# A change to a kernel

A Trainium2 kernel in Tile for eight cores. Each change is traced through the code before it is run; then its result is given, and at the end why.

## The inputs

From the reference program:

~~~python
kernel_name = 'mk_macaron_d1_jaxref_r8_61f9f3'
~~~

The reference program's inputs, by name, type and shape, before any split over the cores:

~~~text
L0_attn_hidden_states: bfloat16 [16, 256, 256]
L0_attn_W_in: bfloat16 [256, 1064]
L0_attn_conv_w: bfloat16 [544, 4]
L0_attn_conv_b: bfloat16 [544]
L0_attn_A_log: bfloat16 [8]
L0_attn_D_skip: bfloat16 [8]
L0_attn_dt_bias: bfloat16 [8]
L0_attn_norm_w: bfloat16 [512]
L0_attn_W_out: bfloat16 [512, 256]
L0_ffn_Wg: bfloat16 [2, 256]
L0_ffn_W0a: bfloat16 [512, 256]
L0_ffn_b0a: bfloat16 [512]
L0_ffn_W0b: bfloat16 [256, 512]
L0_ffn_b0b: bfloat16 [256]
L0_ffn_W1a: bfloat16 [512, 256]
L0_ffn_b1a: bfloat16 [512]
L0_ffn_W1b: bfloat16 [256, 512]
L0_ffn_b1b: bfloat16 [256]
~~~

## The kernel

This version passes the check below.

~~~python
from concourse import bass, mybir
from concourse.libnrt import PhysicalAddress, get_dma_mask_from_physical, logical_to_physical_core_id
BF = mybir.dt.bfloat16
F32 = mybir.dt.float32
ALU = mybir.AluOpType
ACT = mybir.ActivationFunctionType
P = 128
D = 256
F = 512
H = 8
NS = 16
NT = 4
EPS = 1e-5
N_WARM = 6
ORDERED = {mybir.EngineType.PE, mybir.EngineType.Activation, mybir.EngineType.DVE, mybir.EngineType.Pool}
def input_shard_spec():
    return {"L0_attn_hidden_states": (("core_a", "core_b", "hbm"), None, None)}
def row(ap):
    return ap.rearrange("(o n) -> o n", o=1)
def kernel(tc, ins, outs):
    nc = tc.nc
    x_d = ins["L0_attn_hidden_states"][:, :, :].rearrange("b (c p) d -> b p c d", p=P)
    out_d = outs[0]
    PS = bass.MemoryType.PSUM
    with (
        tc.tile_pool(name="const", bufs=1) as cp,
        tc.tile_pool(name="work", bufs=1) as wp,
        tc.tile_pool(name="tmp", bufs=4) as tp,
        tc.tile_pool(name="psA", bufs=5, space=PS) as psA,
        tc.tile_pool(name="psF", bufs=1, space=PS) as psF,
        tc.tile_pool(name="psT", bufs=2, space=PS) as psT,
        tc.manual_schedule(engines=ORDERED),
    ):
        def load(name, ap, shape, eng=nc.sync, dt=BF):
            t = cp.tile(shape, dt, name=name)
            eng.dma_start(out=t[:], in_=ap)
            return t
        g = lambda n: ins["L0_ffn_" + n]
        a = lambda n: ins["L0_attn_" + n]
        onesq = cp.tile([P, P], BF, name="onesq")
        nc.vector.memset(onesq[:], 1.0)
        ones5 = cp.tile([P, H, 64], BF, name="ones5")
        nc.vector.memset(ones5[:], 1.0)
        ident = cp.tile([P, P], BF, name="ident")
        nc.gpsimd.affine_select(out=ident[:], in_=onesq[:], compare_op=ALU.is_equal, fill=0.0, base=0, pattern=[[-1, P]], channel_multiplier=1)
        wa_n, wb_n = [None, None], [None, None]
        xs_in = [load("x0", x_d[0], [P, 2, D]), None]
        wa_n[0] = load("w0a", g("W0a")[:, :].rearrange("(f p) h -> p f h", p=P), [P, 4, D])
        xs_in[1] = load("x1", x_d[1], [P, 2, D])
        wa_n[1] = load("w1a", g("W1a")[:, :].rearrange("(f p) h -> p f h", p=P), [P, 4, D])
        xt = [xs_in[i // 2][:, i % 2, :] for i in range(NT)]
        wb_n[0] = load("w0b", g("W0b")[:, :].rearrange("(k p) f -> p k f", p=P), [P, 2, F])
        wb_n[1] = load("w1b", g("W1b")[:, :].rearrange("(k p) f -> p k f", p=P), [P, 2, F])
        cols = cp.tile([8, P], BF, name="cols")
        nc.gpsimd.dma_start(out=cols[0:4, :], in_=g("b0a")[:].rearrange("(f p) -> f p", p=P))
        nc.gpsimd.dma_start(out=cols[4:8, :], in_=g("b1a")[:].rearrange("(f p) -> f p", p=P))
        tri = cp.tile([P, P], BF, name="tri")
        nc.gpsimd.affine_select(out=tri[:], in_=onesq[:], compare_op=ALU.is_ge, fill=0.0, base=0, pattern=[[1, P]], channel_multiplier=-1)
        usl = cp.tile([P, P], BF, name="usl")
        nc.gpsimd.affine_select(out=usl[:], in_=onesq[:], compare_op=ALU.is_gt, fill=0.0, base=0, pattern=[[-1, P]], channel_multiplier=1)
        cols2 = cp.tile([8, P], BF, name="cols2")
        nc.gpsimd.dma_start(out=cols2[0:4, :], in_=g("Wg")[:, :].rearrange("e (k p) -> (e k) p", p=P))
        nc.gpsimd.dma_start(out=cols2[4:8, :], in_=a("norm_w")[:].rearrange("(f p) -> f p", p=P))
        bb = cp.tile([P, 2, D], BF, name="bb")
        nc.sync.dma_start(out=bb[:, 0, :], in_=g("b0b")[:].partition_broadcast(P))
        nc.sync.dma_start(out=bb[:, 1, :], in_=g("b1b")[:].partition_broadcast(P))
        cw_b = load("cw", a("conv_w")[512:544, :].rearrange("c k -> (c k)").partition_broadcast(P), [P, 32 * 4])
        win = load("win", a("W_in")[:, :].rearrange("(k p) i -> p k i", p=P), [P, 2, 1064])
        alog = load("alog", a("A_log")[:].partition_broadcast(P), [P, H])
        dtb = load("dtb", row(a("dt_bias")[:]), [1, H])
        cvb = load("cvb", a("conv_b")[0:512].partition_broadcast(P), [P, F])
        bcb = cp.tile([112, 1], BF, name="bcb")
        nc.vector.memset(bcb[:], 0.0)
        with nc.allow_non_contiguous_dma(reason="16-entry bias columns"):
            for r in range(4):
                n = 512 + 16 * (r % 2)
                nc.sync.dma_start(out=bcb[32 * r : 32 * r + 16, :], in_=a("conv_b")[n : n + 16].rearrange("(n o) -> n o", o=1))
        dsk = load("dsk", a("D_skip")[:].partition_broadcast(P), [P, H])
        wout_n = load("wout", a("W_out")[:, :].rearrange("(f p) o -> p f o", p=P), [P, 4, D])
        act = nc.scalar.activation
        table = nc.scalar.preload_act_table_set
        table("gelu_and_others")
        warm = psF.tile([P, 512], F32, name="warm")
        def fill(n, cols=448):
            for _ in range(n):
                nc.tensor.matmul(warm[:, 0:cols], lhsT=onesq[:], rhs=ones5[:, 0 : cols // 64, :], start=True, stop=True)
        fill(N_WARM)
        avg = cp.tile([P, P], BF, name="avg")
        nc.vector.memset(avg[:], 1.0 / P)
        mhalf = cp.tile([P, 1], F32, name="mhalf")
        nc.vector.memset(mhalf[:], -0.5)
        def ln_stats(src, between=None):
            st = tp.tile([P, 6], F32, name="st")
            nc.vector.bn_stats(st[:], src)
            if between is not None:
                between()
            mv = tp.tile([P, 2], F32, name="mv", bufs=6)[:]
            nc.vector.bn_aggr(mv, st[:])
            ve = tp.tile([P, 1], F32, name="ve")
            nc.gpsimd.tensor_scalar(ve[:], mv[:, 1:2], 1.0, EPS, op0=ALU.mult, op1=ALU.add)
            rs = tp.tile([P, 1], F32, name="rs", bufs=6)
            nc.gpsimd.tensor_tensor(rs[:], ve[:], mhalf[:], op=ALU.pow)
            return mv, rs
        def ln_stats_pair(srcs, mv=None):
            st = [tp.tile([P, 6], F32, name="st") for _ in srcs]
            for t, src in zip(st, srcs):
                nc.vector.bn_stats(t[:], src)
            if mv is None:
                mv = tp.tile([P, 2, 2], F32, name="mvp", bufs=2)
            for c in range(2):
                nc.vector.bn_aggr(mv[:, c, :], st[c][:])
            ve = tp.tile([P, 2], F32, name="vep")
            nc.gpsimd.tensor_scalar(ve[:], mv[:, :, 1], 1.0, EPS, op0=ALU.mult, op1=ALU.add)
            rs = tp.tile([P, 2], F32, name="rsp")
            nc.gpsimd.tensor_tensor(rs[:], ve[:], mhalf[:].to_broadcast([P, 2]), op=ALU.pow)
            return [(mv[:, c, :], rs[:, c : c + 1]) for c in range(2)]
        def ln_norm(src, stats):
            mv, rs = stats
            xn = tp.tile([P, D], BF, name="xn", bufs=6)
            nc.vector.tensor_scalar(xn[:], src, mv[:, 0:1], rs[:, 0:1], op0=ALU.subtract, op1=ALU.mult)
            return xn
        def to_features(xn, dst):
            pt = psT.tile([P, 2, P], BF, name="xnT", tag="t")
            for k in range(2):
                nc.tensor.transpose(pt[:, k, :], xn[:, k * P : (k + 1) * P], ident[:])
            nc.scalar.copy(dst, pt[:])
        def pair_to_features(x, dst, pool, tag, copy=nc.scalar.copy):
            pt = pool.tile([P, 2, 2, P], BF, name="xnT", tag=tag)
            for j in range(2):
                for k in range(2):
                    nc.tensor.transpose(pt[:, k, j, :], x[j][:, k * P : (k + 1) * P], ident[:])
            copy(dst, pt[:].rearrange("p k j t -> p k (j t)"))
        def half(t, c, o=0):
            return t[:, :, o + c * P : o + (c + 1) * P]
        xrT = [wp.tile([P, 2, 256], BF, name=f"xrT{s}") for s in range(2)]
        mv1 = wp.tile([P, NT, 2], F32, name="mv1")
        st1 = ln_stats_pair(xt[0:2], mv1[:, 0:2, :])
        st1 += ln_stats_pair(xt[2:4], mv1[:, 2:4, :])
        cwr = cp.tile([4, F], BF, name="cwr")
        nc.gpsimd.dma_start(out=cwr[:], in_=a("conv_w")[0:512, :].rearrange("(f p) k -> f (p k)", p=P))
        xp = [wp.tile([P, 2, 260], BF, name=f"xp{s}") for s in range(2)]
        xin = [wp.tile([P, 4, 260], BF, name=f"xin{s}") for s in range(2)]
        for s in range(2):
            nc.gpsimd.memset(xp[s][:, :, 0:4], 0.0)
            nc.gpsimd.memset(xin[s][:, :, 0:4], 0.0)
        wbc = cp.tile([P, 2, 4, 64], BF, name="wbc")
        nc.gpsimd.memset(wbc[:], 0.0)
        blk = cp.tile([P, H, 64], BF, name="blk")
        nc.gpsimd.affine_select(out=blk[:], in_=ones5[:], compare_op=ALU.is_ge, fill=0.0, base=0, pattern=[[-16, H], [0, 64]], channel_multiplier=1)
        nc.gpsimd.affine_select(out=blk[:], in_=blk[:], compare_op=ALU.is_ge, fill=0.0, base=15, pattern=[[16, H], [0, 64]], channel_multiplier=-1)
        rep = cp.tile([80, H, NS], BF, name="rep")
        for r in (0, 64):
            nc.gpsimd.tensor_copy(rep[r : r + 16], ident[r : r + 16, r : r + 16].unsqueeze(1).to_broadcast([16, H, NS]))
        waT = [cp.tile([P, 2, F], BF, name=f"wa{e}T") for e in range(2)]
        wbT = [cp.tile([P, 4, D], BF, name=f"wb{e}T") for e in range(2)]
        def prep_wa(e, copies):
            for k in range(2):
                pt = psA.tile([P, F], BF, name="wt", tag="a")
                for f in range(4):
                    nc.tensor.transpose(pt[:, f * P : (f + 1) * P], wa_n[e][:, f, k * P : (k + 1) * P], ident[:])
                copies[k](waT[e][:, k, :], pt[:])
        def prep_wb(e, copy):
            for fp in range(2):
                pt = psA.tile([P, 2, D], BF, name="wt", tag="a")
                for j in range(2):
                    for k in range(2):
                        f = fp * 2 + j
                        nc.tensor.transpose(pt[:, j, k * P : (k + 1) * P], wb_n[e][:, k, f * P : (f + 1) * P], ident[:])
                copy(wbT[e][:, 2 * fp : 2 * fp + 2, :], pt[:])
        tri8 = cp.tile([P, P, H], BF, name="tri8")
        nc.scalar.copy(tri8[:], tri[:].unsqueeze(2).to_broadcast([P, P, H]))
        xT1 = [wp.tile([P, 2, 256], BF, name=f"xT1_{s}") for s in range(2)]
        xn1 = [ln_norm(xt[0], st1[0]), ln_norm(xt[1], st1[1])]
        prep_wa(0, (nc.scalar.copy, nc.vector.tensor_copy))
        prep_wa(1, (nc.vector.tensor_copy, nc.vector.tensor_copy))
        pair_to_features(xn1[0:2], xT1[0][:], psT, "t")
        def columns(src, name):
            pt = psT.tile([P, 8], BF, name="colT", tag="t")
            nc.tensor.transpose(pt[:], src[:], ident[0:8, 0:8])
            dst = cp.tile([P, 8], F32, name=name)
            nc.vector.tensor_copy(dst[:], pt[:])
            return dst
        colf = columns(cols, "colf")
        def ffn_a(xT, hT, fs=range(4), dve=(0, 2)):
            for f in fs:
                for e in range(2):
                    ph = psA.tile([P, 256], F32, name="ph", tag="a")
                    for k in range(2):
                        nc.tensor.matmul(ph[:], lhsT=waT[e][:, k, f * P : (f + 1) * P], rhs=xT[:, k, :], start=(k == 0), stop=(k == 1))
                    dst = hT[e][:, f, :]
                    if e == 0:
                        act(dst, ph[:], ACT.Gelu, bias=colf[:, f : f + 1])
                    elif f in dve:
                        nc.vector.tensor_scalar(dst, ph[:], colf[:, 4 + f : 5 + f], 0.0, op0=ALU.add, op1=ALU.max)
                    else:
                        nc.scalar.activation(dst, ph[:], ACT.Relu, bias=colf[:, 4 + f : 5 + f])
        def ffn_b_mm(hT, c, bias=None):
            po = psA.tile([P, 2, D], F32, name="po", tag="a")
            if bias is not None:
                nc.tensor.matmul(po[:], lhsT=avg[:], rhs=bias, start=True, stop=False)
            for e in range(2):
                for f in range(4):
                    start = f == 0 and bias is None
                    nc.tensor.matmul(po[:, e, :], lhsT=hT[e][:, f, c * P : (c + 1) * P], rhs=wbT[e][:, f, :], start=start, stop=(f == 3 and (bias is None or e == 1)))
            return po
        def combine(po, res, m, dst):
            y0 = tp.tile([P, D], F32, name="y0")
            nc.vector.scalar_tensor_tensor(y0[:], po[:, 0, :], m[:, 0:1], res, op0=ALU.mult, op1=ALU.add)
            nc.vector.scalar_tensor_tensor(dst, po[:, 1, :], m[:, 1:2], y0[:], op0=ALU.mult, op1=ALU.add)
        def ffn_b(res, hT, c, m, dst, bias=None):
            combine(ffn_b_mm(hT, c, bias), res, m, dst)
        def product(hT, c, e, bias):
            po = psA.tile([P, D], F32, name="po", tag="a")
            nc.tensor.matmul(po[:], lhsT=avg[:], rhs=bias[:, e, :], start=True, stop=False)
            for f in range(4):
                nc.tensor.matmul(po[:], lhsT=hT[e][:, f, c * P : (c + 1) * P], rhs=wbT[e][:, f, :], start=False, stop=(f == 3))
            return po
        def products(hT, c, between=None):
            po = [psA.tile([P, D], F32, name="po", tag="a") for _ in range(2)]
            for fs in (range(3), (3,)):
                for e in range(2):
                    for f in fs:
                        nc.tensor.matmul(po[e][:], lhsT=hT[e][:, f, c * P : (c + 1) * P], rhs=wbT[e][:, f, :], start=(f == 0), stop=(f == 3))
                    if between is not None and e == 0 and f != 3:
                        between()
            return po
        def combine_pair(po, res, m, dst, between=None):
            y0 = tp.tile([P, D], F32, name="y0")
            nc.vector.scalar_tensor_tensor(y0[:], po[0][:], m[:, 0:1], res, op0=ALU.mult, op1=ALU.add)
            if between is not None:
                between()
            nc.vector.scalar_tensor_tensor(dst, po[1][:], m[:, 1:2], y0[:], op0=ALU.mult, op1=ALU.add)
        def first_product(res, hT, c, m, bias):
            po = product(hT, c, 0, bias)
            y = tp.tile([P, D], F32, name="yact")
            act(y[:], po[:], ACT.Copy, scale=m[:, 0:1])
            y0 = tp.tile([P, D], F32, name="y0")
            nc.gpsimd.tensor_tensor(y0[:], y[:], res, op=ALU.add)
            return y0
        def add_wide(t, m, dst):
            nc.vector.scalar_tensor_tensor(dst, t[0][:], m[:, 1:2], t[1][:], op0=ALU.mult, op1=ALU.add)
        hb = cp.tile([P, D], F32, name="hb")
        bd = cp.tile([P, D], F32, name="bd")
        def residual_base(src):
            rb = tp.tile([P, D], F32, name="rb")
            nc.gpsimd.tensor_tensor(rb[:], src, hb[:], op=ALU.add)
            return rb
        def residual(rb, m, eng):
            res = tp.tile([P, D], F32, name="res")
            if eng is nc.vector:
                eng.scalar_tensor_tensor(res[:], bd[:], m[:, 0:1], rb[:], op0=ALU.mult, op1=ALU.add)
                return res
            mb = tp.tile([P, D], F32, name="mb")
            nc.gpsimd.tensor_scalar(mb[:], bd[:], m[:, 0:1], 1.0, op0=ALU.mult, op1=ALU.mult)
            nc.gpsimd.tensor_tensor(res[:], rb[:], mb[:], op=ALU.add)
            return res
        def masks(d, n=2):
            m = tp.tile([P, 2, n], F32, name="m", bufs=4)
            nc.vector.tensor_scalar(m[:, 0, :], d[:], 0.0, 0.5, op0=ALU.is_ge, op1=ALU.mult)
            nc.vector.tensor_scalar(m[:, 1, :], d[:], 0.0, 0.5, op0=ALU.is_lt, op1=ALU.mult)
            return [m[:, :, c] for c in range(n)]
        x1 = [wp.tile([P, D], F32, name=f"x1_{i}") for i in range(NT)]
        h1 = [[wp.tile([P, 4, 256], BF, name=f"h1_{s}{e}") for e in range(2)] for s in range(2)]
        xn1 += [ln_norm(xt[2], st1[2]), ln_norm(xt[3], st1[3])]
        pair_to_features(xt[0:2], xrT[0][:], psA, "a")
        pair_to_features(xt[2:4], xrT[1][:], psA, "a", nc.vector.tensor_copy)
        ffn_a(xT1[0], h1[0], (0,))
        pair_to_features(xn1[2:4], xT1[1][:], psT, "t", nc.vector.tensor_copy)
        ffn_a(xT1[0], h1[0], (1, 2, 3))
        def logits(pr, src):
            for c in range(2):
                for n in range(4):
                    e, k = divmod(n, 2)
                    nc.tensor.matmul(pr[:, c : c + 1], lhsT=src[:, k, c * P : (c + 1) * P], rhs=wgc[:, e, k : k + 1], start=(n == 0), stop=(n == 3))
        colf2 = columns(cols2, "colf2")
        wgc = cp.tile([P, 2, 2], BF, name="wgc")
        nc.gpsimd.tensor_copy(wgc[:, 0, :], colf2[:, 0:2])
        nc.gpsimd.tensor_scalar(wgc[:, 1, :], colf2[:, 2:4], -1.0, 1.0, op0=ALU.mult, op1=ALU.mult)
        ffn_a(xT1[1], h1[1], (0,), dve=())
        pcw = psT.tile([P, 4, 4], BF, name="pcw", tag="t")
        for t in range(4):
            nc.tensor.transpose(pcw[:, t, :], cwr[:].rearrange("f (p k) -> f k p", k=4)[:, t, :], ident[0:4, 0:4])
        cwc = cp.tile([P, 4, 4], F32, name="cwc")
        nc.vector.tensor_copy(cwc[:], pcw[:])
        ffn_a(xT1[1], h1[1], (1,), dve=())
        psw = psT.tile([P, 1], F32, name="psw", tag="t")
        for n in range(4):
            e, k = divmod(n, 2)
            nc.tensor.matmul(psw[:], lhsT=onesq[:], rhs=wgc[:, e, k : k + 1], start=(n == 0), stop=(n == 3))
        nsw = cp.tile([P, 1], F32, name="nsw")
        nc.vector.tensor_scalar(nsw[:], psw[:], -1.0, None, op0=ALU.mult)
        pr = psT.tile([P, NT], F32, name="pr", tag="t")
        for s in range(2):
            logits(pr[:, 2 * s : 2 * s + 2], xrT[s])
        dd = tp.tile([P, NT], F32, name="dd")
        nc.vector.scalar_tensor_tensor(dd[:], mv1[:, :, 0], nsw[:, 0:1], pr[:], op0=ALU.mult, op1=ALU.add)
        mk = masks(dd, NT)
        prep_wb(0, nc.vector.tensor_copy)
        ffn_a(xT1[1], h1[1], (2,), dve=())
        prep_wb(1, nc.vector.tensor_copy)
        bias_b = bb[:]
        aneg = cp.tile([P, H], F32, name="aneg")
        nc.vector.tensor_scalar(aneg[:], alog[:], 70.0, None, op0=ALU.min)
        cwv = cw_b[:].rearrange("p (c k) -> p k c", k=4)
        cdiag = cp.tile([P, 4, 4, P], BF, name="cdiag")
        def prep_diag(f):
            for t in range(4):
                nc.gpsimd.tensor_scalar(cdiag[:, f, t, :], ident[:], cwc[:, t, f : f + 1], 1.0, op0=ALU.mult, op1=ALU.mult)
        prep_diag(0)
        prep_diag(1)
        prep_diag(2)
        prep_diag(3)
        xn2, st2 = [], []
        def norm2(i):
            xn2.append(ln_norm(x1[i][:], st2[i]))
        ffn_b(xt[0], h1[0], 0, mk[0], x1[0][:], bias_b)
        st2.append(ln_stats(x1[0][:]))
        ffn_b(xt[1], h1[0], 1, mk[1], x1[1][:], bias_b)
        ffn_a(xT1[1], h1[1], (3,), dve=())
        table("natural_log_exp_and_others")
        act(aneg[:], aneg[:], ACT.Exp)
        st2.append(ln_stats(x1[1][:], lambda: norm2(0)))
        ffn_b(xt[2], h1[1], 0, mk[2], x1[2][:], bias_b)
        y03 = first_product(xt[3], h1[1], 1, mk[3], bias_b)
        to_features(xn2[0], half(xp[0], 0, 4))
        t3 = product(h1[1], 1, 1, bias_b), y03
        st2.append(ln_stats(x1[2][:], lambda: norm2(1)))
        to_features(xn2[1], half(xp[0], 1, 4))
        add_wide(t3, mk[3], x1[3][:])
        st2.append(ln_stats(x1[3][:]))
        norm2(2)
        for k in range(2):
            for j in range(2):
                c0 = 16 * j
                nc.gpsimd.tensor_mul(wbc[:, k, :, 32 * j : 32 * j + 16], win[:, k, 1024 + c0 : 1040 + c0].unsqueeze(1).to_broadcast([P, 4, 16]), cwv[:, :, c0 : 16 + c0])
        dskf = cp.tile([P, H], F32, name="dskf")
        nc.gpsimd.tensor_copy(dskf[:], dsk[:])
        dI = cp.tile([P, H, P], BF, name="dI")
        for h in range(H):
            nc.gpsimd.tensor_scalar(dI[:, h, :], ident[:], dskf[:, h : h + 1], 1.0, op0=ALU.mult, op1=ALU.mult)
        bcf = cp.tile([112, 1], F32, name="bcf")
        nc.gpsimd.tensor_copy(bcf[:], bcb[:])
        def tok(k, i, t=3):
            s, c = divmod(i, 2)
            o = 1 + t + c * P
            return xp[s][:, k, o : o + P]
        dt, lab = [None, None], [None, None]
        def softplus(s):
            softplus_log(s)
            softplus_dt(s)
        pdts, azs = [None, None], [None, None]
        def softplus_log(s):
            pdt = psT.tile([P, 2, H], F32, name="pdt", tag="t")[:] if s == 0 else warm[:, 480:496].rearrange("p (c h) -> p c h", c=2)
            for c in range(2):
                nc.tensor.matmul(pdt[:, c, :], lhsT=onesq[0:1, :], rhs=dtb[:], start=True, stop=False)
                for k in range(2):
                    nc.tensor.matmul(pdt[:, c, :], lhsT=tok(k, 2 * s + c), rhs=win[:, k, 1056:1064], start=False, stop=(k == 1))
            az = tp.tile([P, 2, H], F32, name="az")
            act(az[:], pdt, ACT.Abs)
            act(az[:], az[:], ACT.Exp, scale=-1.0)
            act(az[:], az[:], ACT.Ln, bias=1.0)
            pdts[s], azs[s] = pdt, az
        def softplus_dt(s):
            pdt, az = pdts[s], azs[s]
            pdts[s] = None
            dt[s] = wp.tile([P, 2, H], F32, name=f"dt{s}")
            nc.vector.scalar_tensor_tensor(dt[s][:], pdt, 0.0, az[:], op0=ALU.max, op1=ALU.add)
            la = tp.tile([P, 2, H], F32, name="la")
            nc.vector.tensor_tensor(la[:], dt[s][:], aneg[:].unsqueeze(1).to_broadcast([P, 2, H]), op=ALU.mult)
            lab[s] = wp.tile([P, 2, H], BF, name=f"lab{s}")
            nc.vector.tensor_scalar(lab[s][:], la[:], -1.0, -104.0, op0=ALU.mult, op1=ALU.max)
        E = [wp.tile([P, H, P], BF, name=f"E{i}") for i in range(NT)]
        def decay_v(i):
            V = tp.tile([P, P, H], BF, name="V", bufs=2)
            nc.vector.tensor_tensor(V[:], tri8[:], lab[i // 2][:, i % 2, :].unsqueeze(1).to_broadcast([P, P, H]), op=ALU.mult)
            return V
        def decay_e(i, V, js=(0, 1)):
            for j in js:
                pd = (psA if j == 0 else psT).tile([P, 64, H], F32, name="pd", tag="a" if j == 0 else "t")
                nc.tensor.matmul(pd[:], lhsT=usl[:], rhs=V[:, 64 * j : 64 * j + 64, :], start=True, stop=True)
                act(E[i][:, :, 64 * j : 64 * j + 64].rearrange("p h t -> p t h"), pd[:], ACT.Exp)
        w0, ecu = [None, None], [None, None]
        def decay_ends():
            pe = psT.tile([P, 2, P + H], F32, name="pe", tag="t")
            for s in range(2):
                arep = tp.tile([P, H, NS], BF, name="arep")
                nc.vector.tensor_copy(arep[:], lab[s][:, 1, :].unsqueeze(2).to_broadcast([P, H, NS]))
                nc.tensor.matmul(pe[:, s, P : P + H], lhsT=usl[:], rhs=lab[s][:, 0, :], start=True, stop=True)
                nc.tensor.matmul(pe[:, s, 0:P], lhsT=arep[:], rhs=tri[:], start=True, stop=True)
            ex = wp.tile([P, 2, P + H], F32, name="ex")
            act(ex[:], pe[:], ACT.Exp)
            for s in range(2):
                ecu[s] = ex[:, s, 0:P]
            return ex
        def decay_weights(ex):
            for s in range(2):
                w0[s] = wp.tile([P, H], F32, name=f"w0_{s}")
                nc.vector.tensor_mul(w0[s][:], ex[:, s, P : P + H], dt[s][:, 0, :])
        px = [None] * NT
        def feature_mm(s, f0, fps):
            out = []
            for fp in fps:
                p = psA.tile([P, 2, 256], F32, name="pgt", tag="a")
                for j in range(2):
                    f = f0 + 2 * fp + j
                    for k in range(2):
                        nc.tensor.matmul(p[:, j, :], lhsT=win[:, k, f * P : (f + 1) * P], rhs=xp[s][:, k, 4:260], start=(k == 0), stop=(k == 1))
                out.append(p)
            return out
        pxin = [[None, None], [None, None]]
        def xin_proj(s, fps=range(2)):
            for fp, p in zip(fps, feature_mm(s, 4, fps)):
                pxin[s][fp] = p
        def xin_evac(s, copy, fps=range(2)):
            for fp in fps:
                copy(xin[s][:, 2 * fp : 2 * fp + 2, 4:260], pxin[s][fp][:])
                pxin[s][fp] = None
        def x_proj(i, fs=range(4)):
            s, c = divmod(i, 2)
            if 0 in fs:
                px[i] = psA.tile([P, F], F32, name="px", tag="a")
                nc.tensor.matmul(px[i][:], lhsT=avg[:], rhs=cvb[:], start=True, stop=False)
            for f in fs:
                for t in range(4):
                    o = 1 + t + c * P
                    nc.tensor.matmul(px[i][:, f * P : (f + 1) * P], lhsT=xin[s][:, f, o : o + P], rhs=cdiag[:, f, t, :], start=False, stop=(f == 3 and t == 3))
        xa, xdt = [None] * NT, [None] * NT
        def x_silu(i):
            xa[i] = wp.tile([P, H, 64], BF, name=f"xa{i}")
            act(xa[i][:].rearrange("p h q -> p (h q)"), px[i][:], ACT.Silu)
        def x_dt(i):
            xdt[i] = wp.tile([P, H, 64], BF, name=f"xdt{i}")
            nc.gpsimd.tensor_tensor(xdt[i][:], xa[i][:], dt[i // 2][:, i % 2, :].unsqueeze(2).to_broadcast([P, H, 64]), op=ALU.mult)
        BC = wp.tile([112, 256], BF, name="BC")
        CT = wp.tile([80, 256], BF, name="CT")
        def bc_proj():
            pbc = psA.tile([P, 256], F32, name="pbc", tag="a")
            for n in range(8):
                t, k = divmod(n, 2)
                for s in range(2):
                    nc.tensor.matmul(pbc[64 * s : 64 * s + 64, :], lhsT=wbc[:, k, t, :], rhs=xp[s][:, k, 1 + t : 257 + t], start=(n == 0), stop=(n == 7))
            return pbc
        ebc = wp.tile([112, 256], F32, name="ebc")
        nbcf = cp.tile([112, 1], F32, name="nbcf")
        nc.gpsimd.tensor_scalar(nbcf[:], bcb[:], -1.0, 0.0, op0=ALU.mult, op1=ALU.add)
        def bc_exp(pbc):
            act(ebc[:], pbc[0:112, :], ACT.Exp, scale=-1.0, bias=nbcf[:])
        def bc_bound():
            nc.vector.tensor_scalar(ebc[:], ebc[:], 1e18, 1.0, op0=ALU.min, op1=ALU.add)
        def bc_silu(pbc):
            nc.vector.scalar_tensor_tensor(BC[:], pbc[0:112, :], bcf[:, 0:1], ebc[:], op0=ALU.add, op1=ALU.mult)
            for r in (0, 64):
                nc.vector.tensor_copy(CT[r : r + 16, :], BC[r + 32 : r + 48, :])
        def bt(s, lo, hi):
            return BC[64 * s : 64 * s + 16, lo:hi]
        def ct(s, lo, hi):
            return CT[64 * s : 64 * s + 16, lo:hi]
        sg = [wp.tile([P, 4, 256], BF, name=f"sg{s}") for s in range(2)]
        pgt = [[None, None], [None, None]]
        def gate(s, fps=range(2)):
            for fp, p in zip(fps, feature_mm(s, 0, fps)):
                pgt[s][fp] = p
        graw = wp.tile([P, 4, 256], BF, name="graw")
        def gate_hold(s, fps):
            for fp in fps:
                nc.vector.tensor_copy(graw[:, 2 * fp : 2 * fp + 2, :], pgt[s][fp][:])
                pgt[s][fp] = graw[:, 2 * fp : 2 * fp + 2, :]
        def gate_silu(s, fps=range(2)):
            for fp in fps:
                act(sg[s][:, 2 * fp : 2 * fp + 2, :], pgt[s][fp] if (s, fp) == (0, 0) else pgt[s][fp][:], ACT.Silu)
        M = [wp.tile([P, H, P], BF, name=f"M{i}") for i in range(NT)]
        BW, CE, Hm = [None, None], [None, None], [None, None]
        G = [None, None]
        pgs = [None, None]
        def scores_mm(s):
            pgs[s] = psA.tile([P, 2, P], F32, name="pg", tag="a")
            for c in range(2):
                nc.tensor.matmul(pgs[s][:, c, :], lhsT=bt(s, c * P, (c + 1) * P), rhs=ct(s, c * P, (c + 1) * P), start=True, stop=True)
        def scores_mask(s):
            G[s] = wp.tile([P, 2, P], BF, name=f"G{s}")
            nc.vector.tensor_tensor(G[s][:], pgs[s][:], tri[:].unsqueeze(1).to_broadcast([P, 2, P]), op=ALU.mult)
            pgs[s] = None
        def scores(s):
            scores_mm(s)
            scores_mask(s)
        def weigh(i):
            nc.vector.tensor_tensor(M[i][:], E[i][:], G[i // 2][:, i % 2, :].unsqueeze(1).to_broadcast([P, H, P]), op=ALU.mult)
        def state_ops(s):
            pb = psT.tile([P, NS], BF, name="pb", tag="t")
            nc.tensor.transpose(pb[:], bt(s, 0, P), ident[64 * s : 64 * s + 16, 64 * s : 64 * s + 16])
            BW[s] = wp.tile([P, H, NS], BF, name=f"bw{s}")
            nc.vector.tensor_tensor(BW[s][:], w0[s][:].unsqueeze(2).to_broadcast([P, H, NS]), pb[:].unsqueeze(1).to_broadcast([P, H, NS]), op=ALU.mult)
            pc = psT.tile([P, P], F32, name="pc", tag="t")
            nc.tensor.matmul(pc[:], lhsT=rep[64 * s : 64 * s + 16], rhs=ct(s, P, 256), start=True, stop=True)
            CE[s] = wp.tile([P, P], BF, name=f"ce{s}")
            nc.vector.tensor_tensor(CE[s][:], pc[:], ecu[s], op=ALU.mult)
        phs = [None, None]
        def state_mm(s):
            phs[s] = psA.tile([P, H, 64], F32, name="phs", tag="a")
            nc.tensor.matmul(phs[s][:], lhsT=BW[s][:], rhs=xa[2 * s][:], start=True, stop=True)
        def state_mask(s):
            Hm[s] = wp.tile([P, H, 64], BF, name=f"hm{s}")
            nc.vector.tensor_tensor(Hm[s][:], phs[s][:], blk[:], op=ALU.mult)
        def state(s):
            state_mm(s)
            state_mask(s)
        x2 = [wp.tile([P, D], F32, name=f"x2_{i}") for i in range(NT)]
        def y_tile(i):
            s, c = divmod(i, 2)
            py = psA.tile([P, 4, P], F32, name="py", tag="a")
            terms = [(xa[i], lambda h: dI[:, h, :])]
            if c == 1:
                terms.append((Hm[s], lambda h: CE[s][:]))
            terms.append((xdt[i], lambda h: M[i][:, h, :]))
            for n, (w, rhs) in enumerate(terms):
                for f in range(4):
                    for q in range(2):
                        h = 2 * f + q
                        nc.tensor.matmul(py[64 * q : 64 * q + 64, f, :], lhsT=w[:, h, :], rhs=rhs(h), start=(n == 0 and f == 0), stop=(n == len(terms) - 1 and f == 3))
            return py
        def y_gate(i, py):
            s, c = divmod(i, 2)
            yg = tp.tile([P, 4, P], BF, name="yg", bufs=2)
            nc.vector.tensor_tensor(yg[:], py[:], sg[s][:, :, c * P : (c + 1) * P], op=ALU.mult)
            sq = tp.tile([P, 4, P], BF, name="sq", bufs=2)
            nc.scalar.activation(sq[:], yg[:], ACT.Square)
            return yg, sq
        def y_proj(t, pz=None):
            if pz is None:
                pz = psA.tile([P, D], F32, name="pz", tag="a")[:]
            for f in range(4):
                nc.tensor.matmul(pz, lhsT=t[0][:, f, :], rhs=wo[:, f, :], start=(f == 0), stop=(f == 3))
            return pz
        def y_norm(t, i):
            sq = t[1]
            pss = warm[:, 448 + i : 449 + i]
            for f in range(4):
                nc.tensor.matmul(pss, lhsT=sq[:, f, :], rhs=onesq[:, 0:1], start=(f == 0), stop=(f == 3))
            vy = tp.tile([P, 1], F32, name="vy")
            nc.vector.tensor_scalar(vy[:], pss, 1.0 / F, EPS, op0=ALU.mult, op1=ALU.add)
            ry = tp.tile([P, 1], F32, name="ry")
            nc.gpsimd.tensor_tensor(ry[:], vy[:], mhalf[:], op=ALU.pow)
            return ry
        def y_norm_pair(ts):
            pss = psT.tile([P, 2], F32, name="pss", tag="t")
            for c in range(2):
                for f in range(4):
                    nc.tensor.matmul(pss[:, c : c + 1], lhsT=ts[c][1][:, f, :], rhs=onesq[:, 0:1], start=(f == 0), stop=(f == 3))
            vy = tp.tile([P, 2], F32, name="vyp")
            nc.vector.tensor_scalar(vy[:], pss[:], 1.0 / F, EPS, op0=ALU.mult, op1=ALU.add)
            ry = tp.tile([P, 2], F32, name="ryp")
            nc.gpsimd.tensor_tensor(ry[:], vy[:], mhalf[:].to_broadcast([P, 2]), op=ALU.pow)
            return [ry[:, c : c + 1] for c in range(2)]
        def y_add(i, pz, ry):
            nc.vector.scalar_tensor_tensor(x2[i][:], pz, ry[:, 0:1], x1[i][:], op0=ALU.mult, op1=ALU.add)
        softplus_log(0)
        xin_proj(0)
        to_features(xn2[2], half(xp[1], 0, 4))
        softplus_dt(0)
        norm2(3)
        v0 = decay_v(0)
        xin_evac(0, nc.scalar.copy)
        gate(0, (0,))
        to_features(xn2[3], half(xp[1], 1, 4))
        x_proj(0, (0,))
        v1 = decay_v(1)
        decay_e(0, v0, (0,))
        softplus_log(1)
        decay_e(0, v0, (1,))
        decay_e(1, v1)
        gate_hold(0, (0,))
        pbc = bc_proj()
        softplus_dt(1)
        v2 = decay_v(2)
        bc_exp(pbc)
        v3 = decay_v(3)
        bc_bound()
        x_proj(0, (1,))
        decay_e(2, v2)
        xin_proj(1, (0,))
        act(ebc[:], ebc[:], ACT.Ln)
        x_proj(0, (2,))
        decay_e(3, v3, (0,))
        act(ebc[:], ebc[:], ACT.Exp, scale=-1.0)
        decay_e(3, v3, (1,))
        xin_proj(1, (1,))
        x_proj(0, (3,))
        ex = decay_ends()
        xin_evac(1, nc.vector.tensor_copy, (0,))
        bc_silu(pbc)
        gate(0, (1,))
        scores_mm(0)
        scores_mm(1)
        xin_evac(1, nc.vector.tensor_copy, (1,))
        scores_mask(0)
        decay_weights(ex)
        weigh(0)
        table("silu_and_others")
        wo = cp.tile([P, 4, D], BF, name="wo")
        for f in range(4):
            nc.gpsimd.tensor_scalar(wo[:, f, :], wout_n[:, f, :], colf2[:, 4 + f : 5 + f], 1.0, op0=ALU.mult, op1=ALU.mult)
        nc.gpsimd.tensor_scalar(hb[:], bb[:, 1, :], 0.5, 1.0, op0=ALU.mult, op1=ALU.mult)
        nc.gpsimd.tensor_tensor(bd[:], bb[:, 0, :], bb[:, 1, :], op=ALU.subtract)
        ov = out_d[:, :, :].rearrange("b l d -> (b l) d").rearrange("(r i p) d -> i p r d", p=P, i=NT)
        xT3 = [wp.tile([P, 2, 256], BF, name=f"xT3_{s}") for s in range(2)]
        h2 = [[wp.tile([P, 4, 256], BF, name=f"h2_{s}{e}") for e in range(2)] for s in range(2)]
        mine = [wp.tile([P, D], BF, name=f"mine{i}") for i in range(NT)]
        every = [wp.tile([P, 7, D], BF, name=f"every{i}") for i in range(NT)]
        def route2(s):
            pr = psT.tile([P, 2], F32, name="pr", tag="t")
            logits(pr, xT3[s])
            return masks(pr)
        with tc.collective(replica_groups=[list(range(8))], shared_outs=[e[:] for e in every], sems=NT) as cc:
            def gather(tiles):
                for arm in tc.SwitchCoreId([mybir.EngineType.Pool, mybir.EngineType.SP], n=512):
                    me = arm.logical % 8
                    base = arm.logical - me
                    def phys(r):
                        return logical_to_physical_core_id(base + r, arm.node_id_4, trn_type="TRN2")
                    def mask(r):
                        return get_dma_mask_from_physical(phys(r), phys(0))
                    if me == 0:
                        cc.wait_entry_barrier(synchronizes=[every[i][:] for i in tiles])
                        for i in tiles:
                            nc.sync.dma_start(out=ov[i][:, 0, :], in_=mine[i][:])
                        for i in tiles:
                            cc.wait_inc(cc.sems[i], sum(bin(mask(r)).count("1") for r in range(1, 8)), acquire=[every[i][:]])
                            nc.sync.dma_start(out=ov[i][:, 1:8, :], in_=every[i][:])
                    else:
                        to = PhysicalAddress.from_phys(phys(0))
                        for i in tiles:
                            cc.remote_dma(every[i][:, me - 1, :], mine[i][:], remote_sem=cc.sems[i], pid=to.pnc, routing_id=arm.pa.rid, dma_engine_mask=mask(me))
            x_silu(0)
            x_dt(0)
            gate_silu(0, (0,))
            x_proj(1)
            state_ops(0)
            weigh(1)
            x_silu(1)
            x_dt(1)
            gate_silu(0, (1,))
            state_mm(0)
            x_proj(2, (0, 1))
            p0 = y_tile(0)
            state_mask(0)
            scores_mask(1)
            y0 = y_gate(0, p0)
            state_ops(1)
            x_proj(2, (2, 3))
            x_silu(2)
            x_dt(2)
            weigh(2)
            p1 = y_tile(1)
            y1 = y_gate(1, p1)
            pz = psA.tile([P, 2, D], F32, name="pz01", tag="a")
            z0 = y_proj(y0, pz[:, 0, :])
            state_mm(1)
            z1 = y_proj(y1, pz[:, 1, :])
            weigh(3)
            r = y_norm_pair((y0, y1))
            x_proj(3)
            x_silu(3)
            x_dt(3)
            gate(1)
            gate_silu(1)
            table("gelu_and_others")
            state_mask(1)
            y_add(0, z0, r[0])
            y_add(1, z1, r[1])
            st3 = ln_stats_pair([x2[0][:], x2[1][:]])
            p2 = y_tile(2)
            y2 = y_gate(2, p2)
            p3 = y_tile(3)
            y3 = y_gate(3, p3)
            fill(1)
            z2 = y_proj(y2)
            xn3 = [ln_norm(x2[i][:], st3[i]) for i in range(2)]
            rb = [residual_base(x2[0][:])]
            r2 = y_norm(y2, 2)
            for c in range(2):
                to_features(xn3[c], half(xT3[0], c))
            z3 = y_proj(y3)
            r3 = y_norm(y3, 3)
            y_add(2, z2, r2)
            ffn_a(xT3[0], h2[0], (0, 1), dve=())
            st3.append(ln_stats(x2[2][:], lambda: y_add(3, z3, r3)))
            st3.append(ln_stats(x2[3][:]))
            rb += [residual_base(x2[i][:]) for i in (1, 2, 3)]
            mk = route2(0)
            ffn_a(xT3[0], h2[0], (2, 3), dve=(2,))
            xn3.append(ln_norm(x2[2][:], st3[2]))
            res = [residual(rb[0], mk[0], nc.vector)]
            xn3.append(ln_norm(x2[3][:], st3[3]))
            po = products(h2[0], 0)
            to_features(xn3[2], half(xT3[1], 0))
            combine_pair(po, res[0][:], mk[0], mine[0][:], lambda: res.append(residual(rb[1], mk[1], nc.vector)))
            po = products(h2[0], 1, lambda: to_features(xn3[3], half(xT3[1], 1)))
            combine_pair(po, res[1][:], mk[1], mine[1][:])
            gather((0, 1))
            ffn_a(xT3[1], h2[1], (0, 1), dve=())
            mk += route2(1)
            res += [residual(rb[i], mk[i], nc.vector) for i in (2, 3)]
            ffn_a(xT3[1], h2[1], (2, 3), dve=(2,))
            for i in (2, 3):
                acc = res[i][:]
                for e, dst in ((0, tp.tile([P, D], F32, name="y0")[:]), (1, mine[i][:])):
                    po = psA.tile([P, D], F32, name="po", tag="a")
                    for f in range(4):
                        nc.tensor.matmul(po[:], lhsT=h2[1][e][:, f, (i - 2) * P : (i - 1) * P], rhs=wbT[e][:, f, :], start=(f == 0), stop=(f == 3))
                    nc.vector.scalar_tensor_tensor(dst, po[:], mk[i][:, e : e + 1], acc, op0=ALU.mult, op1=ALU.add)
                    acc = dst
            gather((2, 3))
~~~

## The check

Each version is built for the chip and then run in the instruction-level simulator with its race detector on. The run must end, and the outputs must be finite and agree with the reference within bounds. A version can fail by a data race, a semaphore race, a deadlock, NaN or inf, wrong values, a read of memory that it has not written, or a refusal by the build. The simulator fills memory that was never written with NaN and refuses most reads of bytes that still belong to an earlier tile. Tile gives a tile its slot at its first write; tiles of one tag take their slots in the order in which the code first writes them, while other ready work may be reordered; a deadlock over slots is found when the kernel is built.

## Change 1, to the kernel above

~~~diff
--- before.py
+++ after.py
@@ -379,7 +379,9 @@
                 pd = (psA if j == 0 else psT).tile([P, 64, H], F32, name="pd", tag="a" if j == 0 else "t")
                 nc.tensor.matmul(pd[:], lhsT=usl[:], rhs=V[:, 64 * j : 64 * j + 64, :], start=True, stop=True)
                 act(E[i][:, :, 64 * j : 64 * j + 64].rearrange("p h t -> p t h"), pd[:], ACT.Exp)
-        w0, ecu = [None, None], [None, None]
+        w0 = wp.tile([P, 2, H], F32, name="w0")
+        ex = wp.tile([P, 2, P + H], F32, name="ex")
+        ecu = ex[:, :, 0:P]
         def decay_ends():
             pe = psT.tile([P, 2, P + H], F32, name="pe", tag="t")
             for s in range(2):
@@ -387,15 +389,10 @@
                 nc.vector.tensor_copy(arep[:], lab[s][:, 1, :].unsqueeze(2).to_broadcast([P, H, NS]))
                 nc.tensor.matmul(pe[:, s, P : P + H], lhsT=usl[:], rhs=lab[s][:, 0, :], start=True, stop=True)
                 nc.tensor.matmul(pe[:, s, 0:P], lhsT=arep[:], rhs=tri[:], start=True, stop=True)
-            ex = wp.tile([P, 2, P + H], F32, name="ex")
             act(ex[:], pe[:], ACT.Exp)
+        def decay_weights():
             for s in range(2):
-                ecu[s] = ex[:, s, 0:P]
-            return ex
-        def decay_weights(ex):
-            for s in range(2):
-                w0[s] = wp.tile([P, H], F32, name=f"w0_{s}")
-                nc.vector.tensor_mul(w0[s][:], ex[:, s, P : P + H], dt[s][:, 0, :])
+                nc.vector.tensor_mul(w0[:, s, :], ex[:, s, P : P + H], dt[s][:, 0, :])
         px = [None] * NT
         def feature_mm(s, f0, fps):
             out = []
@@ -485,19 +482,27 @@
             scores_mask(s)
         def weigh(i):
             nc.vector.tensor_tensor(M[i][:], E[i][:], G[i // 2][:, i % 2, :].unsqueeze(1).to_broadcast([P, H, P]), op=ALU.mult)
-        def state_ops(s):
-            pb = psT.tile([P, NS], BF, name="pb", tag="t")
-            nc.tensor.transpose(pb[:], bt(s, 0, P), ident[64 * s : 64 * s + 16, 64 * s : 64 * s + 16])
-            BW[s] = wp.tile([P, H, NS], BF, name=f"bw{s}")
-            nc.vector.tensor_tensor(BW[s][:], w0[s][:].unsqueeze(2).to_broadcast([P, H, NS]), pb[:].unsqueeze(1).to_broadcast([P, H, NS]), op=ALU.mult)
-            pc = psT.tile([P, P], F32, name="pc", tag="t")
-            nc.tensor.matmul(pc[:], lhsT=rep[64 * s : 64 * s + 16], rhs=ct(s, P, 256), start=True, stop=True)
-            CE[s] = wp.tile([P, P], BF, name=f"ce{s}")
-            nc.vector.tensor_tensor(CE[s][:], pc[:], ecu[s], op=ALU.mult)
+        def state_parts():
+            pb = psT.tile([P, 2, NS], BF, name="pb", tag="t")
+            pc = psT.tile([P, 2, P], F32, name="pc", tag="t")
+            for s in range(2):
+                nc.tensor.transpose(pb[:, s, :], bt(s, 0, P), ident[64 * s : 64 * s + 16, 64 * s : 64 * s + 16])
+            for s in range(2):
+                nc.tensor.matmul(pc[:, s, :], lhsT=rep[64 * s : 64 * s + 16], rhs=ct(s, P, 256), start=True, stop=True)
+            return pb, pc
+        def state_weights(parts):
+            pb, pc = parts
+            bw = wp.tile([P, 2, H, NS], BF, name="bw")
+            nc.vector.tensor_tensor(bw[:], w0[:].unsqueeze(3).to_broadcast([P, 2, H, NS]), pb[:].unsqueeze(2).to_broadcast([P, 2, H, NS]), op=ALU.mult)
+            ce = wp.tile([P, 2, P], BF, name="ce")
+            nc.vector.tensor_tensor(ce[:], pc[:], ecu, op=ALU.mult)
+            for s in range(2):
+                BW[s] = bw[:, s]
+                CE[s] = ce[:, s]
         phs = [None, None]
         def state_mm(s):
             phs[s] = psA.tile([P, H, 64], F32, name="phs", tag="a")
-            nc.tensor.matmul(phs[s][:], lhsT=BW[s][:], rhs=xa[2 * s][:], start=True, stop=True)
+            nc.tensor.matmul(phs[s][:], lhsT=BW[s], rhs=xa[2 * s][:], start=True, stop=True)
         def state_mask(s):
             Hm[s] = wp.tile([P, H, 64], BF, name=f"hm{s}")
             nc.vector.tensor_tensor(Hm[s][:], phs[s][:], blk[:], op=ALU.mult)
@@ -510,7 +515,7 @@
             py = psA.tile([P, 4, P], F32, name="py", tag="a")
             terms = [(xa[i], lambda h: dI[:, h, :])]
             if c == 1:
-                terms.append((Hm[s], lambda h: CE[s][:]))
+                terms.append((Hm[s], lambda h: CE[s]))
             terms.append((xdt[i], lambda h: M[i][:, h, :]))
             for n, (w, rhs) in enumerate(terms):
                 for f in range(4):
@@ -577,23 +582,23 @@
         bc_bound()
         x_proj(0, (1,))
         decay_e(2, v2)
-        xin_proj(1, (0,))
         act(ebc[:], ebc[:], ACT.Ln)
-        x_proj(0, (2,))
         decay_e(3, v3, (0,))
         act(ebc[:], ebc[:], ACT.Exp, scale=-1.0)
         decay_e(3, v3, (1,))
-        xin_proj(1, (1,))
-        x_proj(0, (3,))
-        ex = decay_ends()
-        xin_evac(1, nc.vector.tensor_copy, (0,))
+        xin_proj(1)
+        x_proj(0, (2, 3))
+        decay_ends()
+        xin_evac(1, nc.vector.tensor_copy)
         bc_silu(pbc)
         gate(0, (1,))
+        x_proj(1, (0,))
         scores_mm(0)
         scores_mm(1)
-        xin_evac(1, nc.vector.tensor_copy, (1,))
         scores_mask(0)
-        decay_weights(ex)
+        decay_weights()
+        st_ps = state_parts()
+        state_weights(st_ps)
         weigh(0)
         table("silu_and_others")
         wo = cp.tile([P, 4, D], BF, name="wo")
@@ -633,8 +638,7 @@
             x_silu(0)
             x_dt(0)
             gate_silu(0, (0,))
-            x_proj(1)
-            state_ops(0)
+            x_proj(1, (1, 2, 3))
             weigh(1)
             x_silu(1)
             x_dt(1)
@@ -645,7 +649,6 @@
             state_mask(0)
             scores_mask(1)
             y0 = y_gate(0, p0)
-            state_ops(1)
             x_proj(2, (2, 3))
             x_silu(2)
             x_dt(2)
~~~

### Trace

1. Hunks, in order.
 - a: `w0` becomes a single `wp` tile `[P, 2, H]`; `ex`, `[P, 2, P + H]` as before, is now allocated ahead of `decay_ends`; `ecu` is a view of `ex`.
 - b: `decay_ends` fills the shared `ex`; `decay_weights()` writes `w0[:, s, :]`.
 - c: `state_ops(s)` splits into `state_parts` (`pb [P, 2, NS]`, `pc [P, 2, P]`, tag "t") and `state_weights` (`bw`, `ce`).
 - d, e: `BW[s]`, `CE[s]` are now slices, so their readers drop `[:]`.
 - f: `xin_proj(1)`, `x_proj(0, (2, 3))` and both evacuations are regrouped; `x_proj(1, (0,))` moves before `scores_mm`; the state calls move before `weigh(0)`.
 - g, h: `x_proj(1, (1, 2, 3))` remains inside the collective; both `state_ops` calls are gone.

2. Hunks a and b: who writes `ex` and `w0` before they are read? `act(ex[:], pe[:], ACT.Exp)` writes all 2 x 136 columns. `pe` is filled per s at 0:128 and 128:136. `decay_weights` then reads `ex[:, s, P : P + H]` and `dt[s]`; both `softplus_dt` calls come earlier. It writes both halves of `w0` before `state_weights`. Closed by the call order `decay_ends()`, `decay_weights()`, `state_weights(st_ps)`.

3. Hunk f, slots of `psA` (5, tag "a"). `px[0]` and `pbc` are live when `decay_e(3, v3, (0,))` runs and frees its tile by an Exp. `xin_proj(1)` adds two: four live. `gate(0, (1,))` takes the fifth. `px[1]` needs a slot from the first evacuation, pg0 one from the second, pg1 the one `pbc` leaves at `bc_silu`. Live at that point: px0, gate, px1, pg0, pg1, five in all.
 Can the DVE reach those releases? Its order is the two `arep` copies, two evacuations, then `bc_silu`. The copies need only `lab`; `bc_silu` needs the two ACT passes on `ebc`, issued earlier. None needs PE work later than the waiting tile. Afterwards `scores_mask(0)` frees pg0, `x_silu(0)` frees px0, `x_silu(1)` frees px1 and `gate_silu(0, (1,))` frees the gate. `phs[0]`, `px[2]` and py0 then fit beside pg1. No cycle.

4. Hunk f, slots of `psT` (2). `pe` is freed by the Exp in `decay_ends`; the last `pd` is freed by its Exp. `pb` and `pc` then hold both slots until `state_weights`, which directly follows on the DVE. The next tag "t" tile is `pss`, much later. No cycle.

5. Split `x_proj(1)`: `px[1]` is created and opened with `start=True` in the call with fs `(0,)`. It reads `xin[0][:, 0, 129:257]` for t=0 up to `132:260` for t=3, written by `xin_evac(0, ...)`. The second call adds f=1..3 without a start and stops at f=3, t=3. It has its own bank, so no other start clears it. Closed by `if 0 in fs`.

6. Hunk c, shapes. `w0[:].unsqueeze(3)` broadcasts to [128, 2, 8, 16]; `pb[:].unsqueeze(2)` has free steps 16, 0, 1 over 2, 8, 16. That is three free dims. The Trainium skill gives the tensor-tensor instruction three 3-D patterns with partitions counted separately by the channel count, so this fits. Only one tensor input is in PSUM in each of the two products. `bw[:, s]` keeps [128, 8, 16] and `ce[:, s]` keeps [128, 128], as before.

7. Hunk c, PE writes. s=0: `nc.tensor.transpose(pb[:, 0, :], bt(0, 0, P), ident[0:16, 0:16])`, with operands on partitions 0..15. s=1: `bt(1, 0, P)` is `BC[64:80, 0:128]`, with `ident[64:80, 64:80]`. The tile row follows the operands' start partition: row tile 0 for s=0, row tile 64 for s=1. Both write 128 output partitions of `pb`, at byte columns 0:32 and 32:64 of the same 2 KiB bank.
 Question: does anything hold the second transpose until the first has finished writing? They are adjacent in the PE stream and read `BC`, ready for both. No DVE or ACT access comes between them, so no semaphore wait separates them. The Trainium skill's PSUM page states that different row tiles may not access one PSUM bank at the same time, that software must synchronise them, and that such writes into one bank and quadrant were measured to raise the collision error. Its TensorE page has matmuls in different row groups running concurrently with starts about 4 ns apart, so in-order start and end does not keep them apart. Tile gives two TensorE instructions queue order only, and its exception is precisely different row tiles into one bank.

8. The same for `pc`. `lhsT=rep[0:16]`, `rhs=ct(0, 128, 256)` uses rows 0..15; `lhsT=rep[64:80]`, `rhs=CT[64:80, 128:256]` uses rows 64..79. Outputs `pc[:, 0, :]` and `pc[:, 1, :]` are 128 fp32 columns each, bytes 0:512 and 512:1024 of one bank, on all four quadrants. Each stream is long compared with the 4 ns start distance, so the writes overlap. Disjoint columns do not help, since the hazard goes by bank and quadrant.

9. Were these kept apart before? Each `state_ops(s)` allocated its own `pb` and `pc`. The two scores groups, rows 0 and 64 as well, still use separate tiles, `pgs[0]` and `pgs[1]`. `bc_proj` puts both s into one tile, but with K=128 and different column tiles, which the Trainium skill allows. `pdt` mixes `onesq[0:1, :]` with K=128 matmuls, but both include row group 0. Hunk c therefore brings in a pairing of row tiles that the remaining lines avoid.

10. Accumulation bits: the second `start=True` in `pc` clears bits only, not the first half's data, and neither half accumulates further. This would not produce wrong values.

11. Hunks d, g and h: `state_mm(0)` and `state_mm(1)` follow `state_weights`, which sets both list entries. `CE[s]` is read by y tiles 1 and 3 only, later. `xa[2]` is written before `state_mm(1)`. Closed.

12. Weighing. Slots, first writes and shapes close. What remains is the concurrent write of two row tiles into one bank, first in `pb` and again, over 128 columns, in `pc`. No schedule removes it, because the PE order is fixed and the pairs are adjacent. The forecast is a PSUM bank conflict between TensorE instructions, found in `state_parts`.

Verdict before the run: it fails with a data race (chance of passing: 10 in 100).

### Result

The version failed with a data race.

~~~text
concourse.bass_interp.WorkerRaceCondition: Worker process crashed during simulation: 1 (exit code 1), 2 (exit code 1), 3 (exit code 1), 4 (exit code 1), 5 (exit code 1), 6 (exit code 1), 7 (exit code 1), 8 (exit code 1)
Worker 1 raised bass_rust.PsumBankConflict: PSUM bank conflict (core 0): PE WRITE(pb_767) and the earlier PE WRITE(pb_767) both use PSUM bank 7, partitions 0-31, and nothing orders them: the earlier instruction is PE instruction #496 and engine PE is only synchronized with PE instructions through #444. PSUM collision: two Tensor Engine matmuls from different row tiles (stationary operands at SBUF partitions 0 and 64, tiling mode 32x128) write the same PSUM bank quadrant (partitions 0-127 and 0-127) without ordering. The PE array runs different row tiles of one tiling mode concurrently; on trn2 [cut]
Prior Instruction I-769 :  PE Matmult wait:S[Activation_88]>=43 out=[dt.bfloat16@pb_767_set:[[32, 128], [1, 16]]] in=[dt.bfloat16@ident_118_set:[[128, 16], [1, 16]], dt.bfloat16@BC_573_set:[[256, 16], [1, 128]]] start_tensor_calc=True stop_tensor_calc=True is_transpose=True tile_size=(32, 128) tile_position=(0, 0) ldweights=False  layer=timed_kernel
Current Instruction I-770 :  PE Matmult out=[dt.bfloat16@pb_767_set+16:[[32, 128], [1, 16]]] in=[dt.bfloat16@ident_118_set+8256:[[128, 16], [1, 16]], dt.bfloat16@BC_573_set+16384:[[256, 16], [1, 128]]] start_tensor_calc=True stop_tensor_calc=True is_transpose=True tile_size=(32, 128) tile_position=(64, 0) ldweights=False  update:S[PE_88]+=4 layer=timed_kernel
Prior Instruction Traceback:
File "kernel.py", line 600, in kernel
st_ps = state_parts()
File "kernel.py", line 489, in state_parts
nc.tensor.transpose(pb[:, s, :], bt(s, 0, P), ident[64 * s : 64 * s + 16, 64 * s : 64 * s + 16])
~~~

## Trying a fix

Steps 7 and 8 found this fault. I-769 and I-770 are the two `pb` transposes in `state_parts`, tile positions (0, 0) and (64, 0), both in bank 7. The explanation after "on trn2" is cut. A repair must put each pair, `pc` included, in one row tile.

~~~diff
--- before.py
+++ after.py
@@ -149,7 +149,8 @@
         nc.gpsimd.affine_select(out=blk[:], in_=ones5[:], compare_op=ALU.is_ge, fill=0.0, base=0, pattern=[[-16, H], [0, 64]], channel_multiplier=1)
         nc.gpsimd.affine_select(out=blk[:], in_=blk[:], compare_op=ALU.is_ge, fill=0.0, base=15, pattern=[[16, H], [0, 64]], channel_multiplier=-1)
-        rep = cp.tile([80, H, NS], BF, name="rep")
-        for r in (0, 64):
-            nc.gpsimd.tensor_copy(rep[r : r + 16], ident[r : r + 16, r : r + 16].unsqueeze(1).to_broadcast([16, H, NS]))
+        rep = cp.tile([112, 2, H, NS], BF, name="rep")
+        for s in range(2):
+            r = 64 * s + 32
+            nc.gpsimd.tensor_copy(rep[:, s, :, :], ident[0:112, r : r + 16].unsqueeze(1).to_broadcast([112, H, NS]))
         waT = [cp.tile([P, 2, F], BF, name=f"wa{e}T") for e in range(2)]
         wbT = [cp.tile([P, 4, D], BF, name=f"wb{e}T") for e in range(2)]
@@ -484,15 +485,14 @@
             nc.vector.tensor_tensor(M[i][:], E[i][:], G[i // 2][:, i % 2, :].unsqueeze(1).to_broadcast([P, H, P]), op=ALU.mult)
         def state_parts():
-            pb = psT.tile([P, 2, NS], BF, name="pb", tag="t")
+            pb = psT.tile([P, P], BF, name="pb", tag="t")
             pc = psT.tile([P, 2, P], F32, name="pc", tag="t")
+            nc.tensor.transpose(pb[:, 0:80], BC[0:80, 0:P], ident[0:80, 0:80])
             for s in range(2):
-                nc.tensor.transpose(pb[:, s, :], bt(s, 0, P), ident[64 * s : 64 * s + 16, 64 * s : 64 * s + 16])
-            for s in range(2):
-                nc.tensor.matmul(pc[:, s, :], lhsT=rep[64 * s : 64 * s + 16], rhs=ct(s, P, 256), start=True, stop=True)
-            return pb, pc
+                nc.tensor.matmul(pc[:, s, :], lhsT=rep[:, s, :, :], rhs=BC[:, P:256], start=True, stop=True)
+            return pb[:].rearrange("p (s n) -> p s n", s=2)[:, :, 0:NS], pc
         def state_weights(parts):
             pb, pc = parts
             bw = wp.tile([P, 2, H, NS], BF, name="bw")
-            nc.vector.tensor_tensor(bw[:], w0[:].unsqueeze(3).to_broadcast([P, 2, H, NS]), pb[:].unsqueeze(2).to_broadcast([P, 2, H, NS]), op=ALU.mult)
+            nc.vector.tensor_tensor(bw[:], w0[:].unsqueeze(3).to_broadcast([P, 2, H, NS]), pb.unsqueeze(2).to_broadcast([P, 2, H, NS]), op=ALU.mult)
             ce = wp.tile([P, 2, P], BF, name="ce")
             nc.vector.tensor_tensor(ce[:], pc[:], ecu, op=ALU.mult)
~~~

One transpose of `BC[0:80]` puts both B blocks at columns 0:16 and 64:80. Both `pc` matmuls span partitions 0 to 111 from row 0, and `rep` selects rows 32:48 or 96:112 with zeros elsewhere. `bc_silu` writes all 112 rows, and the unused ones stay finite, so the zero weights are harmless. PSUM slots are unchanged; `rep` grows by 256 bytes per partition. The remaining risks are the strided `pb` view and a fault hidden later, both judged small. Chance of passing: 86 in 100.

The patched version passed the check.

It was not run on a chip. The patch cures the fault and keeps the merged `pb`, `pc`, `bw` and `ce`. It gives up the separate row tiles, and with them any overlap of the two writes. "A repair must put each pair, `pc` included, in one row tile" is too strong: separate banks, or a wait that holds the second write until the first has finished, would also do. No run tested the `pb` and `pc` hunks alone.

## Why change 1 failed

The rule that decides the case comes from the Trainium skill's PSUM page: two row tiles may not write one bank quadrant at the same time, and software has to keep them apart. Before the change, each `state_ops(s)` call had its own `pb` and `pc`, so the two row tiles never wrote one tile, and a later tile in the same slot waits for the last use of the earlier one.

The fault is real on the chip as well: that page measured such matmul writes raising the collision error at 4 or more fp32 columns.

The trace in hindsight. The forecast was right, and step 7 decided it. The first run bears out the doubt over the `pb` pair. It says nothing of step 8's `pc` pair, since the check stopped earlier; in the patched version both `pc` matmuls start at partition 0 and lie in one row tile. The slot counts of steps 3 and 4 are supported by the build, as the failing version reached simulation.

When per-index PSUM tiles are merged into one, check whether the matmuls or transposes that fill it start their operands at different partition groups: with K=16 at partitions 0 and 64 they are different row tiles, and where they write the same bank and quadrant in one tiling mode they need separate banks, a wait or an explicit drain between the two writes, or operands that put both in one row tile.
